# A change to a kernel

A Trainium2 kernel in Tile for eight cores. Each change is traced through the code before it is run; then its result is given, and at the end why.

## The reference

~~~python
import numpy as np
import jax
import jax.numpy as jnp
def _softmax(x, axis=-1):
    return jax.nn.softmax(x, axis=axis)
def _gelu(x):
    return jax.nn.gelu(x, approximate=True)
def _silu(x):
    return jax.nn.silu(x)
def _sigmoid(x):
    return jax.nn.sigmoid(x)
def _layernorm(x, axis=-1, eps=1e-5):
    m = jnp.mean(x, axis=axis, keepdims=True)
    v = jnp.var(x, axis=axis, keepdims=True)
    return (x - m) / jnp.sqrt(v + eps)
def _scatter_add(tgt, idx, src, axis=0):
    return tgt.at[idx].add(src)
def _segment_sum(src, seg, n):
    return jax.ops.segment_sum(src, seg, n)
kernel_name = 'mk_adj_preln_d2_adj_128_77babb'
def setup_float32(seed: int = 0):
    np.random.seed(seed)
    _w = jnp.asarray
    def _rec_inputs():
        import jax
        import jax.numpy as jnp
        _gk = jax.random.key(0)
        x = 7.22e-05 + 1 * jax.random.normal(jax.random.fold_in(_gk, 1), (8, 2048, 128), jnp.float32)
        _a = jax.random.bernoulli(jax.random.fold_in(_gk, 2), 0.0078125, (2048, 2048))
        _a = jnp.logical_or(_a, jnp.swapaxes(_a, -1, -2))
        _a = jnp.logical_or(_a, jnp.eye(2048, dtype=bool))
        _af = _a.astype(jnp.float32)
        _af = _af * jax.random.uniform(jax.random.fold_in(_gk, 3), (2048, 2048), jnp.float32, 0.05, 0.000976562)
        adj = _af
        return x, adj
    x, adj = _rec_inputs()
    def _L0_gnn_setup():
        import jax, jax.numpy as jnp
        import numpy as np
        B, N, F_IN, F_OUT, ORDERS = (32, 2048, 128, 128, 2)
        NUM_MATRICES = 2 * ORDERS + 1
        def _cheb_hops(x0, A, orders):
            hops = []
            x1 = jnp.einsum('bnf,nw->bwf', x0, A)
            hops.append(x1)
            xk_1, xk_2 = (x1, x0)
            for _ in range(2, orders + 1):
                x2 = 2.0 * jnp.einsum('bnf,nw->bwf', xk_1, A) - xk_2
                hops.append(x2)
                xk_1, xk_2 = (x2, xk_1)
            return hops
        key = jax.random.key(0)
        k1, k2, k3, k4, k5 = jax.random.split(key, 5)
        X = jax.random.normal(k1, (B, N, F_IN), dtype=jnp.float32)
        A1 = jax.random.uniform(k2, (N, N), dtype=jnp.float32) * (2.0 / N)
        A2 = jax.random.uniform(k3, (N, N), dtype=jnp.float32) * (2.0 / N)
        stdv = 1.0 / np.sqrt(F_OUT)
        Theta1 = jax.random.uniform(k4, (F_IN * NUM_MATRICES, F_OUT), dtype=jnp.float32, minval=-stdv, maxval=stdv)
        bias = jax.random.uniform(k5, (F_OUT,), dtype=jnp.float32, minval=-stdv, maxval=stdv)
        return {'X': X, 'A1': A1, 'A2': A2, 'Theta1': Theta1, 'bias': bias}
    _L0_gnn_all = _L0_gnn_setup()
    _L0_gnn_in = {k: v for k, v in _L0_gnn_all.items() if k in ('Theta1', 'bias', )}
    del _L0_gnn_all
    def _L1_gnn_setup():
        import jax, jax.numpy as jnp
        import numpy as np
        B, N, F_IN, F_OUT = (4, 4096, 128, 128)
        NEG_SLOPE = 0.2
        EDGE_PROB = 0.05
        key = jax.random.key(0)
        kx, ka, kw, ks, kd = jax.random.split(key, 5)
        x = jax.random.normal(kx, (B, N, F_IN), dtype=jnp.float32)
        a = (jax.random.uniform(ka, (N, N)) < EDGE_PROB).astype(jnp.float32)
        a = a.at[jnp.arange(N), jnp.arange(N)].set(1.0)
        bw = float(np.sqrt(6.0 / (F_IN + F_OUT)))
        w = jax.random.uniform(kw, (F_IN, F_OUT), minval=-bw, maxval=bw, dtype=jnp.float32)
        ba = float(np.sqrt(6.0 / (1 + F_OUT)))
        a_src = jax.random.uniform(ks, (F_OUT,), minval=-ba, maxval=ba, dtype=jnp.float32)
        a_dst = jax.random.uniform(kd, (F_OUT,), minval=-ba, maxval=ba, dtype=jnp.float32)
        return {'x': x, 'a': a, 'w': w, 'a_src': a_src, 'a_dst': a_dst}
    _L1_gnn_all = _L1_gnn_setup()
    _L1_gnn_in = {k: v for k, v in _L1_gnn_all.items() if k in ('w', 'a_src', 'a_dst', )}
    del _L1_gnn_all
    return {
        "x": x,
        "adj": adj,
        "L0_gnn_Theta1": _L0_gnn_in["Theta1"],
        "L0_gnn_bias": _L0_gnn_in["bias"],
        "L1_gnn_w": _L1_gnn_in["w"],
        "L1_gnn_a_src": _L1_gnn_in["a_src"],
        "L1_gnn_a_dst": _L1_gnn_in["a_dst"],
    }
def reference_float32(x, adj, L0_gnn_Theta1, L0_gnn_bias, L1_gnn_w, L1_gnn_a_src, L1_gnn_a_dst):
    import jax
    import jax.numpy as jnp
    def _L0_gnn_ref(X, A1, A2, Theta1, bias):
        import jax, jax.numpy as jnp
        import numpy as np
        B, N, F_IN, F_OUT, ORDERS = (32, 2048, 128, 128, 2)
        NUM_MATRICES = 2 * ORDERS + 1
        def _cheb_hops(x0, A, orders):
            hops = []
            x1 = jnp.einsum('bnf,nw->bwf', x0, A)
            hops.append(x1)
            xk_1, xk_2 = (x1, x0)
            for _ in range(2, orders + 1):
                x2 = 2.0 * jnp.einsum('bnf,nw->bwf', xk_1, A) - xk_2
                hops.append(x2)
                xk_1, xk_2 = (x2, xk_1)
            return hops
        xs = [X] + _cheb_hops(X, A1, ORDERS) + _cheb_hops(X, A2, ORDERS)
        x = jnp.stack(xs, axis=2)
        b, n = (X.shape[0], X.shape[1])
        x = x.reshape(b, n, -1)
        out = jax.nn.relu(x @ Theta1 + bias)
        return out
    def _L1_gnn_ref(x, a, w, a_src, a_dst):
        import jax, jax.numpy as jnp
        import numpy as np
        B, N, F_IN, F_OUT = (4, 4096, 128, 128)
        NEG_SLOPE = 0.2
        EDGE_PROB = 0.05
        h = jnp.einsum('bnf,fo->bno', x, w)
        e_src = jnp.einsum('bno,o->bn', h, a_src)
        e_dst = jnp.einsum('bno,o->bn', h, a_dst)
        e = jax.nn.leaky_relu(e_src[:, :, None] + e_dst[:, None, :], negative_slope=NEG_SLOPE)
        mask = (a > 0)[None, :, :]
        e = jnp.where(mask, e, -jnp.inf)
        alpha = jax.nn.softmax(e, axis=-1)
        out = jnp.einsum('bij,bjo->bio', alpha, h)
        return out
    h = jnp.maximum(_layernorm(x, axis=-1), 0.0)
    x = x + _L0_gnn_ref(h, adj, adj, L0_gnn_Theta1, L0_gnn_bias)
    h = jnp.maximum(_layernorm(x, axis=-1), 0.0)
    x = x + _L1_gnn_ref(h, adj, L1_gnn_w, L1_gnn_a_src, L1_gnn_a_dst)
    return x
_drawn_inputs = setup_float32
def setup_float32(seed=0):
    import zlib
    import numpy as np
    out = dict(_drawn_inputs(seed))
    spreads = {}
    factors = {}
    for name, (base, spread) in spreads.items():
        noise = np.random.default_rng([zlib.crc32(name.encode()), seed]).standard_normal(out[name].shape)
        drawn = base * np.exp(spread * noise) if base else spread * noise
        out[name] = jnp.asarray(drawn.astype(out[name].dtype))
    for name, factor in factors.items():
        out[name] = (out[name] * factor).astype(out[name].dtype)
    return out
def setup_inputs():
    return {k: jnp.asarray(v).astype(jnp.bfloat16) for k, v in setup_float32(0).items()}
def reference(**inputs):
    out = reference_float32(**{k: v.astype(jnp.float32) for k, v in inputs.items()})
    return jax.tree.map(lambda v: v.astype(jnp.bfloat16), out)
~~~

## The kernel

This version passes the check below.

~~~python
from concourse import mybir, bass
A = mybir.AluOpType
AF = mybir.ActivationFunctionType
BF = mybir.dt.bfloat16
F32 = mybir.dt.float32
NB = 16
EPS = 1e-5
def input_shard_spec():
    return {"x": (("core_a", "core_b", "hbm"), None, None)}
def kernel(tc, ins, outs):
    nc = tc.nc
    x, adj = ins["x"], ins["adj"]
    out = outs[0]
    def rows(ap):
        return ap.rearrange("(c p t) f -> p c t f", c=4, t=4)
    with tc.sbuf_pool(name="sb", bufs=1) as sb, tc.sbuf_pool(name="wk", bufs=3) as wk, \
            tc.psum_pool(name="pp", bufs=2) as pp:
        xs = sb.tile([128, NB, 128], BF, name="xs")
        pa_cm = tc.sbuf_pool(name="pa", bufs=1)
        pa = pa_cm.__enter__()
        a = pa.tile([128, NB, 2048], BF, name="a")
        for c in range(4):
            nc.sync.dma_start(out=xs[:, 4 * c:4 * c + 4, :], in_=rows(x[0])[:, c])
        av = rows(adj)
        for k in range(NB):
            nc.sync.dma_start(out=a[:, k, :], in_=av[:, k // 4, k % 4])
        th = sb.tile([128, 5, 128], BF, name="th")
        nc.scalar.dma_start(out=th[:], in_=ins["L0_gnn_Theta1"].rearrange("(m f) o -> f m o", m=5))
        wext = sb.tile([128, 129], BF, name="wext")
        nc.scalar.dma_start(out=wext[:, 0:128], in_=ins["L1_gnn_w"][:, :])
        bias = sb.tile([1, 128], BF, name="bias")
        nc.scalar.dma_start(out=bias[:], in_=ins["L0_gnn_bias"].rearrange("(a f) -> a f", a=1))
        asd = sb.tile([128, 2, 128], BF, name="asd")
        nc.scalar.dma_start(out=asd[:, 0, :], in_=ins["L1_gnn_a_src"].rearrange("(a f) -> a f", a=1).to_broadcast([128, 128]))
        nc.scalar.dma_start(out=asd[:, 1, :], in_=ins["L1_gnn_a_dst"].rearrange("(a f) -> a f", a=1).to_broadcast([128, 128]))
        idn = sb.tile([128, 128], BF, name="idn")
        nc.gpsimd.memset(idn[:], 0.0)
        nc.gpsimd.affine_select(out=idn[:], in_=idn[:], pattern=[[-1, 128]], compare_op=A.not_equal,
                                fill=1.0, base=0, channel_multiplier=1)
        ones = sb.tile([1, 128], BF, name="ones")
        nc.gpsimd.memset(ones[:], 1.0)
        zer = sb.tile([1, 258], BF, name="zer")
        nc.gpsimd.memset(zer[:], 0.0)
        mhalf = sb.tile([128, 4], F32, name="mhalf")
        nc.gpsimd.memset(mhalf[:], -0.5)
        t24 = wk.tile([128, 128], F32, name="t24")
        nc.vector.tensor_tensor(t24[:], th[:, 2, :], th[:, 4, :], A.add)
        thA = sb.tile([128, 128], BF, name="thA")
        nc.vector.tensor_tensor(thA[:], th[:, 0, :], t24[:], A.subtract)
        thB = sb.tile([128, 128], BF, name="thB")
        nc.vector.tensor_tensor(thB[:], th[:, 1, :], th[:, 3, :], A.add)
        thC = sb.tile([128, 128], BF, name="thC")
        nc.vector.tensor_scalar(thC[:], t24[:], 2.0, None, A.mult)
        wa = sb.tile([128, 2], F32, name="wa")
        for q in range(2):
            tmp = wk.tile([128, 128], F32, name="wtmp")
            nc.vector.tensor_tensor(tmp[:], wext[:, 0:128], asd[:, q, :], A.mult)
            nc.vector.reduce_sum(wa[:, q:q + 1], tmp[:], axis=mybir.AxisListType.X)
        nc.vector.tensor_copy(wext[:, 128:129], wa[:, 1:2])
        wsb = sb.tile([128, 128], BF, name="wsb")
        nc.vector.memset(wsb[:], 1.0)
        nc.vector.tensor_scalar(wsb[:], wsb[:], wa[:, 0:1], None, A.mult)
        def layernorm(src, dst):
            st = wk.tile([128, 4, 6], F32, name="st")
            mv = wk.tile([128, 4, 2], F32, name="mv")
            for t in range(4):
                nc.vector.bn_stats(st[:, t, :], src[:, t, :])
                nc.vector.bn_aggr(mv[:, t, :], st[:, t, :])
            ve = wk.tile([128, 4], F32, name="ve")
            nc.vector.tensor_scalar(ve[:], mv[:, :, 1], EPS, None, A.add)
            rs = wk.tile([128, 4], F32, name="rs")
            nc.gpsimd.tensor_tensor(rs[:], ve[:], mhalf[:], A.pow)
            tmp = wk.tile([128, 4, 128], BF, name="lnt")
            for t in range(4):
                nc.vector.tensor_scalar(tmp[:, t, :], src[:, t, :], mv[:, t, 0:1], rs[:, t:t + 1], A.subtract, A.mult)
            nc.vector.tensor_scalar(dst, tmp[:], 0.0, None, A.max)
        h0 = sb.tile([128, NB, 128], BF, name="h0")
        h0T = sb.tile([128, NB, 128], BF, name="h0T")
        for c in range(4):
            layernorm(xs[:, 4 * c:4 * c + 4, :], h0[:, 4 * c:4 * c + 4, :])
        mT = sb.tile([128, NB, 2048], BF, name="mT")
        wv = [a[:, k, :].rearrange("p (c q t) -> p c t q", c=4, t=4) for k in range(NB)]
        p1T = sb.tile([128, 2048], BF, name="p1T")
        p1v = p1T[:].rearrange("p (c q t) -> p c t q", c=4, t=4)
        with tc.psum_pool(name="p1", bufs=1) as p1:
            acc = [p1.tile([128, 512], F32, name=f"acc{q}") for q in range(4)]
            for k in range(NB):
                for q in range(4):
                    nc.tensor.matmul(acc[q][:], lhsT=h0[:, k, :], rhs=a[:, k, 512 * q:512 * q + 512],
                                     start=(k == 0), stop=(k == NB - 1))
                for hf in range(2):
                    pt = pp.tile([128, 8, 128], BF, name="pt")
                    for j in range(8):
                        jb = 8 * hf + j
                        nc.tensor.transpose(pt[:, j, :], wv[k][:, jb // 4, jb % 4, :], idn[:])
                    dst = mT[:, 8 * hf:8 * hf + 8, 128 * k:128 * k + 128]
                    nc.vector.tensor_scalar(dst, pt[:], 0.0, None, A.is_gt)
                if k % 8 == 7:
                    pt = pp.tile([128, 8, 128], BF, name="pt")
                    for j in range(8):
                        nc.tensor.transpose(pt[:, j, :], h0[:, k - 7 + j, :], idn[:])
                    nc.scalar.copy(h0T[:, k - 7:k + 1, :], pt[:])
            for q in range(4):
                (nc.vector.tensor_copy if q % 2 == 0 else nc.scalar.copy)(p1T[:, 512 * q:512 * q + 512], acc[q][:])
        Z = sb.tile([128, NB, 128], BF, name="Z")
        for c in range(4):
            pz = pp.tile([128, 4, 128], F32, name="pz")
            for t in range(4):
                nc.tensor.matmul(pz[:, t, :], lhsT=h0T[:, 4 * c + t, :], rhs=thB[:], start=True, stop=False)
                nc.tensor.matmul(pz[:, t, :], lhsT=p1v[:, c, t, :], rhs=thC[:], start=False, stop=True)
            (nc.vector.tensor_copy if c % 2 == 0 else nc.scalar.copy)(Z[:, 4 * c:4 * c + 4, :], pz[:])
        x1 = sb.tile([128, NB, 128], F32, name="x1")
        hh = sb.tile([128, NB, 129], BF, name="hh")
        dq = sb.tile([128, NB], F32, name="dq")
        dv = sb.tile([128, NB], F32, name="dv")
        r = sb.tile([128, 2048], BF, name="r")
        h2T = sb.tile([128, NB, 128], BF, name="h2T")
        for c in range(4):
            pz = pp.tile([128, 4, 128], F32, name="pz")
            for t in range(4):
                for k in range(NB):
                    nc.tensor.matmul(pz[:, t, :], lhsT=wv[k][:, c, t, :], rhs=Z[:, k, :], start=(k == 0), stop=False)
                nc.tensor.matmul(pz[:, t, :], lhsT=h0T[:, 4 * c + t, :], rhs=thA[:], start=False, stop=False)
                nc.tensor.matmul(pz[:, t, :], lhsT=ones[:], rhs=bias[:], start=False, stop=True)
            blk = slice(4 * c, 4 * c + 4)
            nc.vector.scalar_tensor_tensor(x1[:, blk, :], pz[:], 0.0, xs[:, blk, :], A.max, A.add)
            h2 = wk.tile([128, 4, 128], BF, name="h2")
            layernorm(x1[:, blk, :], h2[:])
            pt = pp.tile([128, 8, 128], BF, name="pt")
            for t in range(4):
                nc.tensor.transpose(pt[:, t, :], h2[:, t, :], idn[:])
            nc.scalar.copy(h2T[:, blk, :], pt[:, 0:4, :])
            ps = pp.tile([128, 4, 128], F32, name="pz")
            nc.tensor.matmul(ps[:].rearrange("p a b -> p (a b)"), lhsT=wsb[:], rhs=h2T[:, blk, :], start=True, stop=True)
            nc.scalar.activation(r[:, 512 * c:512 * c + 512], ps[:].rearrange("p a b -> p (a b)"), AF.Exp, scale=0.8)
            for hf in range(2):
                ph = pp.tile([128, 2, 129], F32, name="pz")
                for t in range(2):
                    nc.tensor.matmul(ph[:, t, :], lhsT=h2T[:, 4 * c + 2 * hf + t, :], rhs=wext[:], start=True, stop=True)
                b0 = 4 * c + 2 * hf
                nc.scalar.activation(dq[:, b0:b0 + 2], ph[:, :, 128], AF.Exp, scale=0.8)
                nc.scalar.activation(dv[:, b0:b0 + 2], ph[:, :, 128], AF.Exp, scale=0.2)
                for t in range(2):
                    nc.vector.tensor_scalar(hh[:, b0 + t, 0:128], ph[:, t, 0:128], dv[:, b0 + t:b0 + t + 1], None, A.mult)
                nc.gpsimd.tensor_copy(hh[:, b0:b0 + 2, 128], dv[:, b0:b0 + 2])
        for s in range(4):
            tiles = [(jc, s) for jc in range(s)] + [(s, ic) for ic in range(s)] + [(s, s)]
            for jc, ic in tiles:
                tt = wk.tile([128, 4, 512], BF, name="tt", bufs=4)
                for t in range(4):
                    jb = 4 * jc + t
                    nc.vector.tensor_scalar(tt[:, t, :], r[:, 512 * ic:512 * ic + 512], dq[:, jb:jb + 1], 1.0, A.mult, A.max)
                m = mT[:, 4 * jc:4 * jc + 4, 512 * ic:512 * ic + 512]
                nc.vector.tensor_tensor(m, m, tt[:], A.mult)
        pa_cm.__exit__(None, None, None)
        pe_cm = tc.sbuf_pool(name="pe", bufs=1)
        pe = pe_cm.__enter__()
        evs = [pe.tile([128, 8, 512], BF, name=f"ev{c}") for c in range(4)]
        ov = out[:, :, :].rearrange("r (c p t) f -> p r c (t f)", c=4, t=4)
        with tc.psum_pool(name="p2", bufs=2) as p2, \
                tc.collective(replica_groups=[list(range(8))], shared_outs=[e[:] for e in evs], sems=4) as cc:
            for ic in range(4):
                pg = [p2.tile([128, 2, 129], F32, name=f"pg{h}") for h in range(2)]
                for h in range(2):
                    nc.tensor.matmul(pg[h][:].rearrange("p a b -> p (a b)"), lhsT=zer[:, 0:128], rhs=zer[:],
                                     start=True, stop=False, skip_group_check=True)
                for jb in range(NB):
                    for t in range(4):
                        i0 = 512 * ic + 128 * t
                        nc.tensor.matmul(pg[t // 2][:, t % 2, :], lhsT=mT[:, jb, i0:i0 + 128], rhs=hh[:, jb, :],
                                         start=False, stop=(jb == NB - 1), skip_group_check=True)
                res = wk.tile([128, 4, 128], BF, name="res")
                for h in range(2):
                    rc = wk.tile([128, 2], F32, name="rc")
                    nc.vector.reciprocal(rc[:], pg[h][:, :, 128])
                    for t in range(2):
                        b = 4 * ic + 2 * h + t
                        nc.vector.scalar_tensor_tensor(res[:, 2 * h + t, :], pg[h][:, t, 0:128], rc[:, t:t + 1], x1[:, b, :], A.mult, A.add)
                inc = cc.remote_dma_broadcast_einops(evs[ic][:], res[:].rearrange("p a b -> p (a b)"),
                                                     remote_sem=cc.sems[ic], repeat="R p f -> S p R f")
                cc.wait_inc(cc.sems[ic], inc, acquire=[evs[ic][:]])
                nc.sync.dma_start(out=ov[:, :, ic, :], in_=evs[ic][:])
        pe_cm.__exit__(None, None, None)
~~~

## The check

Each version is built for the chip and then run in the instruction-level simulator with its race detector on. The run must end, and the outputs must be finite and agree with the reference within bounds. A version can fail by a data race, a semaphore race, a deadlock, NaN or inf, wrong values, a read of memory that it has not written, or a refusal by the build. The simulator fills memory that was never written with NaN and refuses most reads of bytes that still belong to an earlier tile. Tile gives a tile its slot at its first write; tiles of one tag take their slots in the order in which the code first writes them, while other ready work may be reordered; a deadlock over slots is found when the kernel is built.

## Change 1, to the kernel above

~~~diff
--- before.py
+++ after.py
@@ -1,38 +1,60 @@
-from concourse import mybir, bass
+from concourse import mybir, bass, libnrt
 A = mybir.AluOpType
 AF = mybir.ActivationFunctionType
 BF = mybir.dt.bfloat16
 F32 = mybir.dt.float32
 NB = 16
 EPS = 1e-5
+POOL_TT = {(1, 1), (1, 2), (2, 2), (0, 3), (2, 3)}
 def input_shard_spec():
     return {"x": (("core_a", "core_b", "hbm"), None, None)}
+def route(arm, dst_rank):
+    lg = arm.logical - arm.logical % 8 + dst_rank
+    lg %= libnrt.TRN2_NUM_CORES_PER_NODE
+    pd = libnrt.logical_to_physical_core_id(lg, arm.node_id_4, trn_type="TRN2")
+    ps = arm.pa.phys
+    pa = libnrt.PhysicalAddress.from_phys(pd)
+    assert pd // 8 == ps // 8
+    return pa, libnrt.get_dma_mask_from_physical(ps, pd)
+def arrivals(arm, dst_rank):
+    n = 0
+    base = arm.logical - arm.logical % 8
+    pd = libnrt.logical_to_physical_core_id((base + dst_rank) % 128, arm.node_id_4, trn_type="TRN2")
+    for r in range(8):
+        ps = libnrt.logical_to_physical_core_id((base + r) % 128, arm.node_id_4, trn_type="TRN2")
+        n += libnrt.get_dma_mask_from_physical(ps, pd).bit_count()
+    return n
 def kernel(tc, ins, outs):
     nc = tc.nc
     x, adj = ins["x"], ins["adj"]
     out = outs[0]
+    pid = nc.partition_id()
     def rows(ap):
         return ap.rearrange("(c p t) f -> p c t f", c=4, t=4)
+    evd = nc.dram_tensor("evd", [4, 8, 128, 512], BF)
+    groups = [list(range(8))]
     with tc.sbuf_pool(name="sb", bufs=1) as sb, tc.sbuf_pool(name="wk", bufs=3) as wk, \
             tc.psum_pool(name="pp", bufs=2) as pp:
         xs = sb.tile([128, NB, 128], BF, name="xs")
-        pa_cm = tc.sbuf_pool(name="pa", bufs=1)
-        pa = pa_cm.__enter__()
-        a = pa.tile([128, NB, 2048], BF, name="a")
+        a = [sb.tile([128, 2048], BF, name=f"a{k}") for k in range(NB)]
+        th = sb.tile([128, 5, 128], BF, name="th")
+        wext = sb.tile([128, 129], BF, name="wext")
+        bias = sb.tile([1, 128], BF, name="bias")
+        asd = sb.tile([128, 2, 128], BF, name="asd")
         for c in range(4):
             nc.sync.dma_start(out=xs[:, 4 * c:4 * c + 4, :], in_=rows(x[0])[:, c])
         av = rows(adj)
         for k in range(NB):
-            nc.sync.dma_start(out=a[:, k, :], in_=av[:, k // 4, k % 4])
-        th = sb.tile([128, 5, 128], BF, name="th")
-        nc.scalar.dma_start(out=th[:], in_=ins["L0_gnn_Theta1"].rearrange("(m f) o -> f m o", m=5))
-        wext = sb.tile([128, 129], BF, name="wext")
-        nc.scalar.dma_start(out=wext[:, 0:128], in_=ins["L1_gnn_w"][:, :])
-        bias = sb.tile([1, 128], BF, name="bias")
-        nc.scalar.dma_start(out=bias[:], in_=ins["L0_gnn_bias"].rearrange("(a f) -> a f", a=1))
-        asd = sb.tile([128, 2, 128], BF, name="asd")
-        nc.scalar.dma_start(out=asd[:, 0, :], in_=ins["L1_gnn_a_src"].rearrange("(a f) -> a f", a=1).to_broadcast([128, 128]))
-        nc.scalar.dma_start(out=asd[:, 1, :], in_=ins["L1_gnn_a_dst"].rearrange("(a f) -> a f", a=1).to_broadcast([128, 128]))
+            nc.sync.dma_start(out=a[k][:], in_=av[:, k // 4, k % 4])
+            if k == 2:
+                nc.sync.dma_start(out=th[:], in_=ins["L0_gnn_Theta1"].rearrange("(m f) o -> f m o", m=5))
+                nc.sync.dma_start(out=wext[:, 0:128], in_=ins["L1_gnn_w"][:, :])
+                nc.sync.dma_start(out=bias[:], in_=ins["L0_gnn_bias"].rearrange("(a f) -> a f", a=1))
+                nc.sync.dma_start(out=asd[:, 0, :], in_=ins["L1_gnn_a_src"].rearrange("(a f) -> a f", a=1).to_broadcast([128, 128]))
+                nc.sync.dma_start(out=asd[:, 1, :], in_=ins["L1_gnn_a_dst"].rearrange("(a f) -> a f", a=1).to_broadcast([128, 128]))
+        own = sb.tile([128, 2048], BF, name="own")
+        nc.sync.dma_start(out=own[:], in_=adj.rearrange("(s t) w -> s t w", t=4)[bass.ds((pid // 4 + 2) * 128, 128), bass.ds(pid % 4, 1), :]
+                          .rearrange("s a w -> s (a w)"))
         idn = sb.tile([128, 128], BF, name="idn")
         nc.gpsimd.memset(idn[:], 0.0)
         nc.gpsimd.affine_select(out=idn[:], in_=idn[:], pattern=[[-1, 128]], compare_op=A.not_equal,
@@ -41,8 +63,26 @@
         nc.gpsimd.memset(ones[:], 1.0)
         zer = sb.tile([1, 258], BF, name="zer")
         nc.gpsimd.memset(zer[:], 0.0)
-        mhalf = sb.tile([128, 4], F32, name="mhalf")
-        nc.gpsimd.memset(mhalf[:], -0.5)
+        epst = sb.tile([128, 1], F32, name="epst")
+        nc.gpsimd.memset(epst[:], EPS)
+        def layernorm(src, dst):
+            st = wk.tile([128, 4, 6], F32, name="st")
+            mv = wk.tile([128, 4, 2], F32, name="mv")
+            for t in range(4):
+                nc.vector.bn_stats(st[:, t, :], src[:, t, :])
+                nc.vector.bn_aggr(mv[:, t, :], st[:, t, :])
+            rs = wk.tile([128, 4], F32, name="rs")
+            nc.scalar.activation(rs[:], mv[:, :, 1], AF.Ln, bias=epst[:])
+            nc.scalar.activation(rs[:], rs[:], AF.Exp, scale=-0.5)
+            nm = wk.tile([128, 4], F32, name="nm")
+            nc.vector.scalar_tensor_tensor(nm[:], mv[:, :, 0], -1.0, rs[:], A.mult, A.mult)
+            for t in range(4):
+                nc.scalar.activation(dst[:, t, :], src[:, t, :], AF.Relu, bias=nm[:, t:t + 1], scale=rs[:, t:t + 1])
+        nc.scalar.preload_act_table_set("natural_log_exp_and_others")
+        h0 = [sb.tile([128, 4, 128], BF, name=f"h0_{c}") for c in range(4)]
+        h0T = [sb.tile([128, 8, 128], BF, name=f"h0T_{c}") for c in range(2)]
+        for c in range(4):
+            layernorm(xs[:, 4 * c:4 * c + 4, :], h0[c][:])
         t24 = wk.tile([128, 128], F32, name="t24")
         nc.vector.tensor_tensor(t24[:], th[:, 2, :], th[:, 4, :], A.add)
         thA = sb.tile([128, 128], BF, name="thA")
@@ -60,124 +100,167 @@
         wsb = sb.tile([128, 128], BF, name="wsb")
         nc.vector.memset(wsb[:], 1.0)
         nc.vector.tensor_scalar(wsb[:], wsb[:], wa[:, 0:1], None, A.mult)
-        def layernorm(src, dst):
-            st = wk.tile([128, 4, 6], F32, name="st")
-            mv = wk.tile([128, 4, 2], F32, name="mv")
-            for t in range(4):
-                nc.vector.bn_stats(st[:, t, :], src[:, t, :])
-                nc.vector.bn_aggr(mv[:, t, :], st[:, t, :])
-            ve = wk.tile([128, 4], F32, name="ve")
-            nc.vector.tensor_scalar(ve[:], mv[:, :, 1], EPS, None, A.add)
-            rs = wk.tile([128, 4], F32, name="rs")
-            nc.gpsimd.tensor_tensor(rs[:], ve[:], mhalf[:], A.pow)
-            tmp = wk.tile([128, 4, 128], BF, name="lnt")
-            for t in range(4):
-                nc.vector.tensor_scalar(tmp[:, t, :], src[:, t, :], mv[:, t, 0:1], rs[:, t:t + 1], A.subtract, A.mult)
-            nc.vector.tensor_scalar(dst, tmp[:], 0.0, None, A.max)
-        h0 = sb.tile([128, NB, 128], BF, name="h0")
-        h0T = sb.tile([128, NB, 128], BF, name="h0T")
-        for c in range(4):
-            layernorm(xs[:, 4 * c:4 * c + 4, :], h0[:, 4 * c:4 * c + 4, :])
-        mT = sb.tile([128, NB, 2048], BF, name="mT")
-        wv = [a[:, k, :].rearrange("p (c q t) -> p c t q", c=4, t=4) for k in range(NB)]
-        p1T = sb.tile([128, 2048], BF, name="p1T")
-        p1v = p1T[:].rearrange("p (c q t) -> p c t q", c=4, t=4)
+        mA = [[sb.tile([128, 4, 512], BF, name=f"mA{jc}{ic}") for ic in range(2)] for jc in range(4)]
+        mB = [sb.tile([128, 8, 512], BF, name=f"mB{jc}") for jc in range(4)]
+        wv = [a[k][:].rearrange("p (c q t) -> p c t q", c=4, t=4) for k in range(NB)]
+        wo = own[:].rearrange("p (c q t) -> p c t q", c=4, t=4)
+        p1T = [sb.tile([128, 512], BF, name=f"p1T{c}") for c in range(4)]
+        p1v = [p1T[c][:].rearrange("p (q t) -> p t q", t=4) for c in range(4)]
         with tc.psum_pool(name="p1", bufs=1) as p1:
             acc = [p1.tile([128, 512], F32, name=f"acc{q}") for q in range(4)]
             for k in range(NB):
                 for q in range(4):
-                    nc.tensor.matmul(acc[q][:], lhsT=h0[:, k, :], rhs=a[:, k, 512 * q:512 * q + 512],
+                    nc.tensor.matmul(acc[q][:], lhsT=h0[k // 4][:, k % 4, :], rhs=a[k][:, 512 * q:512 * q + 512],
                                      start=(k == 0), stop=(k == NB - 1))
-                for hf in range(2):
+                if k < 8 and k % 2 == 1:
+                    for jc in range(4):
+                        pt = pp.tile([128, 4, 256], BF, name="pt")
+                        for t in range(4):
+                            for kk in range(2):
+                                nc.tensor.transpose(pt[:, t, 128 * kk:128 * kk + 128], wv[k - 1 + kk][:, jc, t, :], idn[:])
+                        i0 = 128 * ((k - 1) % 4)
+                        nc.vector.tensor_scalar(mA[jc][k // 4][:, :, i0:i0 + 256], pt[:], 0.0, None, A.is_gt)
+                if k in (9, 11):
+                    h = (k - 9) // 2
                     pt = pp.tile([128, 8, 128], BF, name="pt")
                     for j in range(8):
-                        jb = 8 * hf + j
-                        nc.tensor.transpose(pt[:, j, :], wv[k][:, jb // 4, jb % 4, :], idn[:])
-                    dst = mT[:, 8 * hf:8 * hf + 8, 128 * k:128 * k + 128]
-                    nc.vector.tensor_scalar(dst, pt[:], 0.0, None, A.is_gt)
-                if k % 8 == 7:
-                    pt = pp.tile([128, 8, 128], BF, name="pt")
-                    for j in range(8):
-                        nc.tensor.transpose(pt[:, j, :], h0[:, k - 7 + j, :], idn[:])
-                    nc.scalar.copy(h0T[:, k - 7:k + 1, :], pt[:])
+                        nc.tensor.transpose(pt[:, j, :], h0[2 * h + j // 4][:, j % 4, :], idn[:])
+                    nc.scalar.copy(h0T[h][:], pt[:])
             for q in range(4):
-                (nc.vector.tensor_copy if q % 2 == 0 else nc.scalar.copy)(p1T[:, 512 * q:512 * q + 512], acc[q][:])
-        Z = sb.tile([128, NB, 128], BF, name="Z")
+                (nc.vector.tensor_copy if q % 2 == 0 else nc.scalar.copy)(p1T[q][:], acc[q][:])
+        cc_cm = tc.collective(replica_groups=groups, shared_outs=[m[:] for m in mB] + [evd[:, :, :, :]], sems=8)
+        cc = cc_cm.__enter__()
+        mo = [sb.tile([128, 512], BF, name=f"mo{jc}") for jc in range(4)]
+        for h in range(2):
+            pt = pp.tile([128, 8, 128], BF, name="pt")
+            for j in range(8):
+                nc.tensor.transpose(pt[:, j, :], wo[:, 2 * h + j // 4, j % 4, :], idn[:])
+            for g in range(2):
+                nc.vector.tensor_scalar(mo[2 * h + g][:].rearrange("p (a b) -> p a b", a=4), pt[:, 4 * g:4 * g + 4, :], 0.0, None, A.is_gt)
+        Z = [sb.tile([128, 4, 128], BF, name=f"Z{c}") for c in range(4)]
         for c in range(4):
             pz = pp.tile([128, 4, 128], F32, name="pz")
             for t in range(4):
-                nc.tensor.matmul(pz[:, t, :], lhsT=h0T[:, 4 * c + t, :], rhs=thB[:], start=True, stop=False)
-                nc.tensor.matmul(pz[:, t, :], lhsT=p1v[:, c, t, :], rhs=thC[:], start=False, stop=True)
-            (nc.vector.tensor_copy if c % 2 == 0 else nc.scalar.copy)(Z[:, 4 * c:4 * c + 4, :], pz[:])
-        x1 = sb.tile([128, NB, 128], F32, name="x1")
-        hh = sb.tile([128, NB, 129], BF, name="hh")
-        dq = sb.tile([128, NB], F32, name="dq")
-        dv = sb.tile([128, NB], F32, name="dv")
-        r = sb.tile([128, 2048], BF, name="r")
-        h2T = sb.tile([128, NB, 128], BF, name="h2T")
-        for c in range(4):
+                nc.tensor.matmul(pz[:, t, :], lhsT=h0T[c // 2][:, 4 * (c % 2) + t, :], rhs=thB[:], start=True, stop=False)
+                nc.tensor.matmul(pz[:, t, :], lhsT=p1v[c][:, t, :], rhs=thC[:], start=False, stop=True)
+            (nc.vector.tensor_copy if c % 2 == 0 else nc.scalar.copy)(Z[c][:], pz[:])
+        for jc in range(4):
+            inc = cc.remote_dma_broadcast_einops(mB[jc][:], mo[jc][:], remote_sem=cc.sems[jc], repeat="R p f -> S p R f")
+            cc.wait_inc(cc.sems[jc], inc, acquire=[mB[jc][:]])
+        x1 = [sb.tile([128, 4, 128], F32, name=f"x1_{c}") for c in range(4)]
+        hh = [sb.tile([128, 4, 129], BF, name=f"hh{c}") for c in range(4)]
+        dq = [sb.tile([128, 4], F32, name=f"dq{c}") for c in range(4)]
+        dv = [sb.tile([128, 4], F32, name=f"dv{c}") for c in range(4)]
+        r = sb.tile([128, 4, 512], BF, name="r")
+        h2T = [sb.tile([128, 4, 128], BF, name=f"h2T{c}") for c in range(4)]
+        def hop2(c):
             pz = pp.tile([128, 4, 128], F32, name="pz")
             for t in range(4):
                 for k in range(NB):
-                    nc.tensor.matmul(pz[:, t, :], lhsT=wv[k][:, c, t, :], rhs=Z[:, k, :], start=(k == 0), stop=False)
-                nc.tensor.matmul(pz[:, t, :], lhsT=h0T[:, 4 * c + t, :], rhs=thA[:], start=False, stop=False)
+                    nc.tensor.matmul(pz[:, t, :], lhsT=wv[k][:, c, t, :], rhs=Z[k // 4][:, k % 4, :], start=(k == 0), stop=False)
+                nc.tensor.matmul(pz[:, t, :], lhsT=h0T[c // 2][:, 4 * (c % 2) + t, :], rhs=thA[:], start=False, stop=False)
                 nc.tensor.matmul(pz[:, t, :], lhsT=ones[:], rhs=bias[:], start=False, stop=True)
-            blk = slice(4 * c, 4 * c + 4)
-            nc.vector.scalar_tensor_tensor(x1[:, blk, :], pz[:], 0.0, xs[:, blk, :], A.max, A.add)
+            return pz
+        def post(c, pz):
+            nc.vector.scalar_tensor_tensor(x1[c][:], pz[:], 0.0, xs[:, 4 * c:4 * c + 4, :], A.max, A.add)
             h2 = wk.tile([128, 4, 128], BF, name="h2")
-            layernorm(x1[:, blk, :], h2[:])
+            layernorm(x1[c], h2)
             pt = pp.tile([128, 8, 128], BF, name="pt")
             for t in range(4):
                 nc.tensor.transpose(pt[:, t, :], h2[:, t, :], idn[:])
-            nc.scalar.copy(h2T[:, blk, :], pt[:, 0:4, :])
-            ps = pp.tile([128, 4, 128], F32, name="pz")
-            nc.tensor.matmul(ps[:].rearrange("p a b -> p (a b)"), lhsT=wsb[:], rhs=h2T[:, blk, :], start=True, stop=True)
-            nc.scalar.activation(r[:, 512 * c:512 * c + 512], ps[:].rearrange("p a b -> p (a b)"), AF.Exp, scale=0.8)
+            nc.scalar.copy(h2T[c][:], pt[:, 0:4, :])
+            ps = pp.tile([128, 512], F32, name="ps", tag="pt")
+            nc.tensor.matmul(ps[:], lhsT=wsb[:], rhs=h2T[c][:].rearrange("p a b -> p (a b)"), start=True, stop=True)
+            nc.scalar.activation(r[:, c, :], ps[:], AF.Exp, scale=0.8)
             for hf in range(2):
-                ph = pp.tile([128, 2, 129], F32, name="pz")
+                ph = pp.tile([128, 2, 129], F32, name="ps", tag="pt")
                 for t in range(2):
-                    nc.tensor.matmul(ph[:, t, :], lhsT=h2T[:, 4 * c + 2 * hf + t, :], rhs=wext[:], start=True, stop=True)
-                b0 = 4 * c + 2 * hf
-                nc.scalar.activation(dq[:, b0:b0 + 2], ph[:, :, 128], AF.Exp, scale=0.8)
-                nc.scalar.activation(dv[:, b0:b0 + 2], ph[:, :, 128], AF.Exp, scale=0.2)
+                    nc.tensor.matmul(ph[:, t, :], lhsT=h2T[c][:, 2 * hf + t, :], rhs=wext[:], start=True, stop=True)
+                b0 = 2 * hf
+                nc.scalar.activation(dq[c][:, b0:b0 + 2], ph[:, :, 128], AF.Exp, scale=0.8)
+                nc.scalar.activation(dv[c][:, b0:b0 + 2], ph[:, :, 128], AF.Exp, scale=0.2)
                 for t in range(2):
-                    nc.vector.tensor_scalar(hh[:, b0 + t, 0:128], ph[:, t, 0:128], dv[:, b0 + t:b0 + t + 1], None, A.mult)
-                nc.gpsimd.tensor_copy(hh[:, b0:b0 + 2, 128], dv[:, b0:b0 + 2])
-        for s in range(4):
-            tiles = [(jc, s) for jc in range(s)] + [(s, ic) for ic in range(s)] + [(s, s)]
-            for jc, ic in tiles:
+                    nc.scalar.activation(hh[c][:, b0 + t, 0:128], ph[:, t, 0:128], AF.Copy, scale=dv[c][:, b0 + t:b0 + t + 1])
+                nc.vector.tensor_copy(hh[c][:, b0:b0 + 2, 128], dv[c][:, b0:b0 + 2])
+        def T(jc, ic):
+            if ic < 2:
+                m = mA[jc][ic][:]
                 tt = wk.tile([128, 4, 512], BF, name="tt", bufs=4)
                 for t in range(4):
-                    jb = 4 * jc + t
-                    nc.vector.tensor_scalar(tt[:, t, :], r[:, 512 * ic:512 * ic + 512], dq[:, jb:jb + 1], 1.0, A.mult, A.max)
-                m = mT[:, 4 * jc:4 * jc + 4, 512 * ic:512 * ic + 512]
-                nc.vector.tensor_tensor(m, m, tt[:], A.mult)
-        pa_cm.__exit__(None, None, None)
-        pe_cm = tc.sbuf_pool(name="pe", bufs=1)
-        pe = pe_cm.__enter__()
-        evs = [pe.tile([128, 8, 512], BF, name=f"ev{c}") for c in range(4)]
-        ov = out[:, :, :].rearrange("r (c p t) f -> p r c (t f)", c=4, t=4)
-        with tc.psum_pool(name="p2", bufs=2) as p2, \
-                tc.collective(replica_groups=[list(range(8))], shared_outs=[e[:] for e in evs], sems=4) as cc:
-            for ic in range(4):
-                pg = [p2.tile([128, 2, 129], F32, name=f"pg{h}") for h in range(2)]
+                    nc.vector.tensor_scalar(tt[:, t, :], r[:, ic, :], dq[jc][:, t:t + 1], 1.0, A.mult, A.max)
+            else:
+                m = mB[jc][:, 4 * (ic - 2):4 * (ic - 2) + 4, :]
+                tt = wk.tile([128, 4, 512], BF, name="tt", bufs=4)
+                tv = tt[:].rearrange("p i (j b) -> p i j b", j=4)
+                for t in range(4):
+                    nc.vector.tensor_scalar(tv[:, :, t, :], r[:, ic, :].rearrange("p (i b) -> p i b", i=4),
+                                            dq[jc][:, t:t + 1], 1.0, A.mult, A.max)
+            (nc.gpsimd if (jc, ic) in POOL_TT else nc.vector).tensor_tensor(m, m, tt[:], A.mult)
+        def P(jc, jb, ic, ib):
+            if ic < 2:
+                return mA[jc][ic][:, jb, 128 * ib:128 * ib + 128]
+            return mB[jc][:, 4 * (ic - 2) + ib, 128 * jb:128 * jb + 128]
+        pg = {}
+        def gat(ic, jcs, p2):
+            if ic not in pg:
+                pg[ic] = [p2.tile([128, 2, 129], F32, name=f"pg{ic}_{h}", tag=f"pg{ic % 2}_{h}") for h in range(2)]
                 for h in range(2):
-                    nc.tensor.matmul(pg[h][:].rearrange("p a b -> p (a b)"), lhsT=zer[:, 0:128], rhs=zer[:],
+                    nc.tensor.matmul(pg[ic][h][:].rearrange("p a b -> p (a b)"), lhsT=zer[:, 0:128], rhs=zer[:],
                                      start=True, stop=False, skip_group_check=True)
-                for jb in range(NB):
+            for jc in jcs:
+                for jb in range(4):
                     for t in range(4):
-                        i0 = 512 * ic + 128 * t
-                        nc.tensor.matmul(pg[t // 2][:, t % 2, :], lhsT=mT[:, jb, i0:i0 + 128], rhs=hh[:, jb, :],
-                                         start=False, stop=(jb == NB - 1), skip_group_check=True)
-                res = wk.tile([128, 4, 128], BF, name="res")
-                for h in range(2):
-                    rc = wk.tile([128, 2], F32, name="rc")
-                    nc.vector.reciprocal(rc[:], pg[h][:, :, 128])
-                    for t in range(2):
-                        b = 4 * ic + 2 * h + t
-                        nc.vector.scalar_tensor_tensor(res[:, 2 * h + t, :], pg[h][:, t, 0:128], rc[:, t:t + 1], x1[:, b, :], A.mult, A.add)
-                inc = cc.remote_dma_broadcast_einops(evs[ic][:], res[:].rearrange("p a b -> p (a b)"),
-                                                     remote_sem=cc.sems[ic], repeat="R p f -> S p R f")
-                cc.wait_inc(cc.sems[ic], inc, acquire=[evs[ic][:]])
-                nc.sync.dma_start(out=ov[:, :, ic, :], in_=evs[ic][:])
-        pe_cm.__exit__(None, None, None)
+                        nc.tensor.matmul(pg[ic][t // 2][:, t % 2, :], lhsT=P(jc, jb, ic, t), rhs=hh[jc][:, jb, :],
+                                         start=False, stop=(jc == 3 and jb == 3), skip_group_check=True)
+        res = {}
+        def fin(ic):
+            res[ic] = wk.tile([128, 4, 128], BF, name="res", bufs=4)
+            for h in range(2):
+                rc = wk.tile([128, 2], F32, name="rc")
+                nc.vector.reciprocal(rc[:], pg[ic][h][:, :, 128])
+                for t in range(2):
+                    nc.vector.scalar_tensor_tensor(res[ic][:, 2 * h + t, :], pg[ic][h][:, t, 0:128], rc[:, t:t + 1],
+                                                   x1[ic][:, 2 * h + t, :], A.mult, A.add)
+        ov = out[:, :, :].rearrange("r (c p t) f -> c r p (t f)", c=4, t=4)
+        def send(ics):
+            for arm in tc.SwitchCoreId([mybir.EngineType.Pool], n=256):
+                pa, mask = route(arm, 0)
+                for ic in ics:
+                    cc.remote_dma(evd[ic, arm.logical % 8], res[ic][:].rearrange("p a b -> p (a b)"),
+                                  remote_sem=cc.sems[4 + ic], pid=pa.pnc, routing_id=pa.rid, dma_engine_mask=mask)
+                if arm.logical % 8 == 0:
+                    for ic in ics:
+                        cc.wait_inc(cc.sems[4 + ic], arrivals(arm, 0), acquire=[evd[ic]])
+            for ic in ics:
+                nc.sync.dma_start(out=ov[ic], in_=evd[ic])
+        with tc.psum_pool(name="p2", bufs=1) as p2:
+            z0 = hop2(0)
+            z1 = hop2(1)
+            post(0, z0)
+            z2 = hop2(2)
+            post(1, z1)
+            T(0, 0)
+            z3 = hop2(3)
+            post(2, z2)
+            for jc, ic in [(1, 0), (1, 1), (0, 1)]:
+                T(jc, ic)
+            post(3, z3)
+            for jc, ic in [(2, 0), (2, 1), (1, 2), (0, 2), (2, 2)]:
+                T(jc, ic)
+            gat(0, [0, 1, 2], p2)
+            for jc, ic in [(3, 0), (3, 1), (3, 2)]:
+                T(jc, ic)
+            gat(1, [0, 1, 2], p2)
+            gat(0, [3], p2)
+            fin(0)
+            for jc, ic in [(0, 3), (1, 3), (2, 3), (3, 3)]:
+                T(jc, ic)
+            gat(1, [3], p2)
+            fin(1)
+            gat(2, [0, 1, 2, 3], p2)
+            fin(2)
+            gat(3, [0, 1, 2, 3], p2)
+            fin(3)
+            send([0, 1])
+            send([2, 3])
+        cc_cm.__exit__(None, None, None)
~~~

### Trace

1. Hunks in order.
 - Imports add `libnrt`, `POOL_TT`, `route` and `arrivals`.
 - `pid` and DRAM tensor `evd` [4,8,128,512] appear. `a` becomes 16 tiles in `sb`, and pools `pa` and `pe` vanish.
 - Weight loads move to the sync queue after k = 2, and `own` is loaded by `pid`.
 - The layernorm goes to ScalarE (Ln, Exp, Relu).
 - `mT` splits into `mA[jc][ic]` (ic 0, 1) and `mB[jc]` (ic 2, 3). The latter is filled by broadcasts of `mo[jc]` on sems 0..3.
 - `h0`, `h0T`, `p1T`, `Z`, `x1`, `hh`, `dq`, `dv` and `h2T` split per block. `ps` and `ph` move to tag `pt`.
 - The tail becomes `T`, `P`, `gat`, `fin` and `send`, with results going to rank 0 on sems 4..7.

2. Does SBUF still hold all this without the `pa`/`pe` reuse?
 - Bytes per partition in `sb`: xs 4096, a 65536, th 1280, wext 258, bias 256, asd 512, own 4096, idn 256, ones 256, zer 516, epst 4, h0 4096, h0T 4096, thA/B/C 768, wa 8, wsb 256, mA 32768, mB 32768, p1T 4096, mo 4096, Z 4096, x1 8192, hh 4128, dq and dv 128, r 4096, h2T 4096. The sum is 184754.
 - `wk`: st 288, mv 96, rs 48, nm 48, t24 1536, wtmp 1536, h2 3072, tt 16384, res 4096, rc 24, giving 27128.
 - The total is 211882. Rounding the small tiles up to 32 bytes adds 502, giving 212384. The Trainium skill's SBUF page gives about 208 KiB usable, which is 212992. It fits, with a few hundred bytes over.

3. PSUM. `pp` has tags `pt` and `pz`, two banks each, so four. `p1` takes four and closes. `p2` with bufs=1 has tags `pg0_0`, `pg0_1`, `pg1_0`, `pg1_1`, again four. `pt` as [128,4,256] BF is 2048 bytes and `ps` [128,512] F32 is 2048 bytes. Eight banks, never more.

4. Can slots deadlock?
 - z0 and z1 fill `pz`. `post(0, z0)` reads z0 before z2 is first written, `post(1, z1)` comes before z3, and no other tile takes `pz` then.
 - Within `post`, the `pt` order is pt, ps, ph, ph, each read before the next but one is needed.
 - `gat(2)` takes `pg0_*` after `fin(0)`, and `gat(3)` takes `pg1_*` after `fin(1)`. `res` has four slots for four live tiles. No cycle appears.

5. Mask indices.
 - At k = 1, i0 = 0 and blocks 0 and 1 go to `mA[jc][0]` columns 0..255. At k = 5, i0 = 0 in `mA[jc][1]`. At k = 7, i0 = 256. All eight blocks are covered.
 - `own` rows are 4*((pid//4+2)*128+p)+pid%4, which is block 8+pid: pid 0 gives block 8, pid 5 gives block 13 (c = 3, t = 1), pid 7 gives block 15.
 - `mo[2*h+g]` takes j = 4g+t, so jc = 2h+g. The broadcast puts rank R in `mB[jc][:, R, :]`.
 - `P` reads `4 * (ic - 2) + ib`, so ic = 3, ib = 1 reads R = 5, block 13. This agrees.

6. In `T` for ic ≥ 2, `tv[:, :, t, :]` is [128,4,128] and `r[:, ic, :]` viewed (i b) has the same shape. The product lays out i, then j, then b, as `mB` does. The `POOL_TT` operands are all in SBUF, so GpSimd may run them.

7. Is each mask scaled before `gat` reads it? All 16 pairs occur once. `gat(0,[0,1,2])` follows (0,0), (1,0) and (2,0); `gat(1,[0,1,2])` follows (0,1), (1,1) and (2,1); jc = 3 parts follow (3,0) and (3,1); ic = 2 and 3 follow all theirs. T(1,2) needs `r[:, 2]` and dq[1], written by `post(2)` and `post(1)`.

8. Accumulation: the `zer` matmul with `start=True` clears each `pg` bank and writes 258 zeros; later ones add with `start=False`. Interleaved ic 0 and 1 sit in different banks, so no first-matmul clear strikes the other, the hazard in the Trainium skill's PSUM page.

9. Layernorm: `rs` = exp(-0.5*ln(var+EPS)), `nm` = -mean*rs, then Relu(rs*x+nm). This equals the reference. Ln and Exp share the preloaded set, as the Trainium skill's ScalarE page says; `epst` is memset before use. Copy with a `[128,1]` scale is an ordinary ACTIVATE operand.

10. `h0T` at k = 9 takes h = 0 and at k = 11 takes h = 1, giving 16 blocks. `p1v[c]` views p1T[c] as (q t), matching column 512c+4q+t.

11. Broadcasts of `mB`: nothing local writes `mB` before `cc.wait_inc(cc.sems[jc], inc, acquire=[mB[jc][:]])`, and each sem counts one broadcast. Every core sends jc = 0 before waiting on it, so no circular wait arises. The in-place `T` follows the acquire, when all eight slices have landed.

12. `send`: each core writes `evd[ic, arm.logical % 8]` on rank 0 and raises sem 4+ic there. Rank 0 waits for `arrivals(arm, 0)`, which sums `bit_count()` of the masks from the same function `route` uses, over all eight ranks including itself. Senders and waiter count alike if each engine in the mask adds one; the body of `remote_dma` is left out. The four sems are distinct, so calls cannot meet one another's waits.

13. On cores 1..7 the arm has no wait, yet `nc.sync.dma_start(out=ov[ic], in_=evd[ic])` runs everywhere. There `evd` holds nothing written, so those cores copy NaN fill into their own `out`. Is that a failure? It is if every core's output is compared, or if a DMA from unwritten DRAM is refused. Which core's `out` is compared is not printed. `input_shard_spec` shards only `x`, and the full `out` is formed on rank 0, consistent with only rank 0 being taken. This remains open.

14. Rank 0's output read follows the acquire of `evd[ic]` in its arm, and `ov` is "c r p (t f)", matching `evd[ic]` as [r, p, 512]. Its values are complete.

15. Weighing. Space, banks, slots, indices and orders close. The riskiest new access is the read of `evd` on cores other than 0. On rank 0 it is closed by `cc.wait_inc(cc.sems[4 + ic], arrivals(arm, 0), acquire=[evd[ic]])`; elsewhere no line closes it, and only the taking of rank 0's result makes it harmless. A failure, if any, would be an unwritten read there. The forecast leans to a pass, with that doubt kept.

Verdict before the run: it passes the check (chance of passing: 60 in 100).

### Result

The version produced NaN or inf.

~~~text
concourse.bass_interp.WorkerFailure: Worker process crashed during simulation: 2 (exit code 1), 3 (exit code 1), 4 (exit code 1), 5 (exit code 1), 6 (exit code 1), 7 (exit code 1), 8 (exit code 1)
Worker 2 raised bass_rust.NonfiniteError: evd has 524288 nan elements, 100%
(The other workers' errors are in this exception's `raised`, and on stderr.)
~~~

## Trying a fix

Step 13 found it. Workers 2 to 8 match cores 1 to 7, and worker 2's 524288 NaN elements are one `evd[ic]` (8 * 128 * 512), read unwritten by `nc.sync.dma_start(out=ov[ic], in_=evd[ic])`. The read belongs in rank 0's arm, on Pool, that arm's engine.

~~~diff
--- before.py
+++ after.py
@@ -232,6 +232,5 @@
                     for ic in ics:
                         cc.wait_inc(cc.sems[4 + ic], arrivals(arm, 0), acquire=[evd[ic]])
-            for ic in ics:
-                nc.sync.dma_start(out=ov[ic], in_=evd[ic])
+                        nc.gpsimd.dma_start(out=ov[ic], in_=evd[ic])
         with tc.psum_pool(name="p2", bufs=1) as p2:
             z0 = hop2(0)
~~~

Only rank 0 now reads `evd`, and inside its arm that read waits for the arm's own count. Pool on rank 0 may stand at the first copies before `send([2, 3])`, but no other core waits for rank 0's sends there, so no circle forms. Space is unchanged. The new risk is that cores 1 to 7 never write `out`, which fails if their outputs are inspected; a wrong arrival count could also surface. A pass is more likely. Chance of passing: 77 in 100.

The patched version passed the check.

The run confirms that copying only in rank 0's arm closes the unwritten read and that this check accepts `out` left unwritten on the other seven cores; the patched version was not run on a chip. The patch cures the fault. It gives up the sync queue for that copy, and on rank 0 Pool may wait for `send([0, 1])`'s arrivals before `send([2, 3])` pushes. No other printed read of `evd` needs mending.

## Why change 1 failed

The deciding rule comes from the stated check: DRAM that was never written holds NaN, and a DMA that reads it stops the run, whether or not its result is used. Before the change each core received every slice by `cc.remote_dma_broadcast_einops`, so a copy to `out` on every core read only written bytes.

On a chip only the checker objects: the other cores would copy meaningless bytes into `out`, while the gathering on rank 0 depends on none of them. That rests on rank 0's `out` being the one used, which the passing repair supports, since no other core writes `out` there; no chip run shows it.

The trace in hindsight. Step 13 found the very line and the very fill, then left it "open" by asking which core's `out` is compared. That question does not decide the case: the stated check fails a DMA's read of unwritten bf16 DRAM on any core. The unconditional copy beside `route(arm, 0)` sufficed to predict seven failing cores.

Step 15 repeats this: "only the taking of rank 0's result makes it harmless" assumes that the check looks at outputs alone.

Step 12 speaks of a waiter on rank 0. `cc.wait_inc` by default only declares a count; it is the later read of `evd[ic]` that waits. In the failing version that read stands after the join and waits for the largest count over the arms, to which the join pads the other arms, but a count brings no data to the other cores. In the patched version the read stands in rank 0's arm and waits for that arm's count.

Step 2's 184754 and 212384 recount correctly, and the build did reach simulation.

To carry over. When a gather to all cores becomes a gather to one rank, check that each core reads only those bytes of the receive buffer that it has received or written itself. A DMA that reads such a bf16 buffer on a core that has done neither fails this check even if its result is never used.
